# A change to a kernel

A Trainium2 kernel in Tile. Each change is traced through the code before it is run; then its result is given, and at the end why.

## The inputs

From the reference program:

~~~python
kernel_name = 'mk_adj_seq_d1_adj_256_870abe'
def setup_inputs(seed: int = 0):
    np.random.seed(seed)
    _w = jnp.asarray
    def _rec_inputs():
        import jax
        import jax.numpy as jnp
        _gk = jax.random.key(seed)
        x = -9.806e-05 + 1 * jax.random.normal(jax.random.fold_in(_gk, 1), (16, 1024, 256), jnp.float32)
        _a = jax.random.bernoulli(jax.random.fold_in(_gk, 2), 0.00390625, (1024, 1024))
        _a = jnp.logical_or(_a, jnp.swapaxes(_a, -1, -2))
        _a = jnp.logical_or(_a, jnp.eye(1024, dtype=bool))
        _af = _a.astype(jnp.float32)
        _af = _af * jax.random.uniform(jax.random.fold_in(_gk, 3), (1024, 1024), jnp.float32, 0.05, 0.189921)
        adj = _af
        return x, adj
    x, adj = _rec_inputs()
    def _L0_gnn_setup():
        import jax, jax.numpy as jnp
        import numpy as np
        B, C, D = (16, 128, 256)
        key = jax.random.key(seed)
        ks = jax.random.split(key, 12)
        s = 0.05
        return {'h_t': jax.random.normal(ks[0], (B, C, D), jnp.float32), 'A_a': jax.random.normal(ks[1], (C, C), jnp.float32) * s, 'A_m': jax.random.normal(ks[2], (C, C), jnp.float32) * s, 'W1': jax.random.normal(ks[3], (2 * D, D), jnp.float32) * s, 'b1': jax.random.normal(ks[4], (D,), jnp.float32) * s, 'W2': jax.random.normal(ks[5], (D, 1), jnp.float32) * s, 'b2': jax.random.normal(ks[6], (1,), jnp.float32) * s, 'Wa': jax.random.normal(ks[7], (D, D), jnp.float32) * s, 'ba': jax.random.normal(ks[8], (D,), jnp.float32) * s, 'Wm': jax.random.normal(ks[9], (D, D), jnp.float32) * s, 'bm': jax.random.normal(ks[10], (D,), jnp.float32) * s, 'beta1': jnp.float32(1.0), 'beta2': jnp.float32(1.0), 'beta3': jnp.float32(1.0)}
    _L0_gnn_all = _L0_gnn_setup()
    _L0_gnn_in = {k: v for k, v in _L0_gnn_all.items() if k in ('W1', 'b1', 'W2', 'b2', 'Wa', 'ba', 'Wm', 'bm', 'beta1', 'beta2', 'beta3', )}
    del _L0_gnn_all
    return {
        "x": x,
        "adj": adj,
        "L0_gnn_W1": _L0_gnn_in["W1"],
        "L0_gnn_b1": _L0_gnn_in["b1"],
        "L0_gnn_W2": _L0_gnn_in["W2"],
        "L0_gnn_b2": _L0_gnn_in["b2"],
        "L0_gnn_Wa": _L0_gnn_in["Wa"],
        "L0_gnn_ba": _L0_gnn_in["ba"],
        "L0_gnn_Wm": _L0_gnn_in["Wm"],
        "L0_gnn_bm": _L0_gnn_in["bm"],
        "L0_gnn_beta1": _L0_gnn_in["beta1"],
        "L0_gnn_beta2": _L0_gnn_in["beta2"],
        "L0_gnn_beta3": _L0_gnn_in["beta3"],
    }
~~~

## The kernel

This version passes the check below.

~~~python
from contextlib import ExitStack
import concourse.bass as bass
import concourse.tile as tile
from concourse import bass_isa, mybir
from concourse._compat import with_exitstack
FP = mybir.dt.float32
FR = mybir.dt.float32r
I32 = mybir.dt.int32
AF = mybir.ActivationFunctionType
ALU = mybir.AluOpType
AX = mybir.AxisListType
P = 128
@with_exitstack
def kernel_body(
    ctx: ExitStack,
    tc: tile.TileContext,
    x: bass.AP,
    xT: bass.AP,
    adj: bass.AP,
    adjT: bass.AP,
    W1: bass.AP,
    b1: bass.AP,
    W2: bass.AP,
    b2: bass.AP,
    Wa: bass.AP,
    ba: bass.AP,
    Wm: bass.AP,
    bm: bass.AP,
    beta1: bass.AP,
    beta2: bass.AP,
    beta3: bass.AP,
    out: bass.AP,
):
    nc = tc.nc
    B, N, D = x.shape
    NT = N // P
    DC = D // P
    GB = 4
    NG = B // GB
    GD = GB * D
    W = 64
    NW = P // W
    TW = 5
    E = TW * P
    S = 24
    V = 32
    HALVES = [[0], [0], [0, 1], [1], [1]]
    OFF = [0, V, 2 * V, 4 * V, 5 * V, 6 * V]
    RC = 5 + S
    BIG = float(N * N)
    assert D == 256 and DC == 2 and NW == 2 and S % 8 == 0
    const = ctx.enter_context(tc.tile_pool(name="const", bufs=1))
    dram = ctx.enter_context(tc.tile_pool(name="dram", bufs=1, space=bass.MemoryType.DRAM))
    table = [dram.tile([N, 2 * GD], FP, name=f"table{g}") for g in range(NG)]
    adj_flat = adjT.rearrange("v (u one) -> (v u) one", one=1)
    x_rows = x.rearrange("b n d -> n b d")
    xT_rows = xT.rearrange("b (c p) n -> p (b c) n", p=P)
    def load_rows(src, n, name):
        t = const.tile([P, n], FP, name=name)
        nc.scalar.dma_start(t, bass.AP(tensor=src.tensor, offset=src.offset, ap=[[0, P], [1, n]]))
        return t
    def load_weights(src, name):
        t = const.tile([P, DC, D], FP, name=name)
        nc.scalar.dma_start(t, src.rearrange("(c p) k -> p c k", p=P))
        return t
    w_u = load_weights(W1[0:D], "w_u")
    w_v = load_weights(W1[D:2 * D], "w_v")
    b1_b = load_rows(b1, D, "b1_b")
    w2_b = load_rows(W2, D, "w2_b")
    b2_b = load_rows(b2, 1, "b2_b")
    def fixed(shape, name, dt=FP):
        return const.tile(shape, dt, name=name)
    ones = fixed([P, 2], "ones")
    nc.vector.memset(ones[:, 0:1], 1.0)
    nc.vector.memset(ones[:, 1:2], -1.0)
    ukey = fixed([P, N], "ukey")
    nc.vector.tensor_tensor_scan(ukey, ones[:, 0:1].to_broadcast([P, N]), ones[:, 1:2].to_broadcast([P, N]),
                                 float(N + 1), ALU.mult, ALU.add)
    upto = fixed([P, E], "upto")
    nc.vector.tensor_scalar(upto, ukey[:, :E], -1.0, float(N), ALU.mult, ALU.add)
    rows32 = fixed([P, 32], "rows32")
    nc.vector.transpose(rows32, upto[:, :32])
    row = rows32[:, 0:1]
    for q in range(1, P // 32):
        sl = slice(32 * q, 32 * q + 32)
        nc.vector.tensor_scalar(row[sl], row[sl], float(32 * q), None, ALU.add)
    late = fixed([P, 1], "late")
    nc.vector.tensor_scalar(late, row, float(W), None, ALU.is_ge)
    soon = fixed([P, 1], "soon")
    nc.vector.tensor_scalar(soon, row, float(W), None, ALU.is_lt)
    inw = fixed([P, 1], "inw")
    nc.vector.scalar_tensor_tensor(inw, late, -float(W), row, ALU.mult, ALU.add)
    upper = fixed([P, 1], "upper")
    nc.vector.tensor_scalar(upper, inw, float(V), None, ALU.is_ge)
    lower = fixed([P, 1], "lower")
    nc.vector.tensor_scalar(lower, inw, float(V), None, ALU.is_lt)
    MID = TW // 2
    until = fixed([P, 1], "until")
    nc.vector.tensor_scalar(until, upper, float((TW - 1 - MID) * P), float((MID + 1) * P), ALU.mult, ALU.add)
    since = fixed([P, 1], "since")
    nc.vector.tensor_scalar(since, upper, float(MID * P), None, ALU.mult)
    base = fixed([P, 1], "base")
    nc.vector.tensor_scalar(base, upper, float(E), None, ALU.mult)
    ahead = fixed([P, P], "ahead")
    below = fixed([P, P], "below")
    hv = fixed([P, 2 * NW, 1], "hv")
    for q in range(2 * NW):
        nc.vector.tensor_tensor(hv[:, q, :], late if q // 2 else soon, upper if q % 2 else lower, ALU.mult)
    nc.vector.memset(below, 0.0)
    for q in range(2 * NW):
        c = slice(q * V, (q + 1) * V)
        nc.vector.tensor_scalar(ahead[:, c], upto[:, c], row, hv[:, q, :], ALU.is_le if q % 2 else ALU.is_gt, ALU.mult)
        if q % 2:
            nc.vector.tensor_scalar(ahead[:, c], ahead[:, c], -1.0, None, ALU.mult)
            nc.vector.tensor_copy(below[:, c], hv[:, q - 1, :].to_broadcast([P, V]))
    slot_of = fixed([P, NW, TW], "slot_of")
    for w in range(NW):
        nc.vector.tensor_scalar(slot_of[:, w, :], upto[:, :TW], float(P), row, ALU.mult, ALU.add)
    swap = fixed([P, P], "swap", FR)
    for w in range(NW):
        nc.vector.tensor_scalar(swap[:, w * W:(w + 1) * W], upto[:, (1 - w) * W:(2 - w) * W], row, None, ALU.is_equal)
    ident = fixed([P, P], "ident")
    nc.vector.tensor_scalar(ident, upto[:, :P], row, None, ALU.is_equal)
    place = fixed([P, 2, V], "place")
    nc.vector.tensor_copy(place.rearrange("p k v -> p (k v)"), upto[:, :W])
    slot, nth = upto, upto[:, :S]
    unit = fixed([P, P], "unit", FR)
    nc.vector.tensor_scalar(unit, upto[:, :P], 0.0, None, ALU.is_ge)
    edge = fixed([P, 1], "edge")
    nc.vector.tensor_scalar(edge, inw, 0.0, None, ALU.is_equal)
    def spread(parts, v):
        nc.vector.tensor_copy(parts, v)
        nc.vector.tensor_tensor(parts[W:], v[W:], parts[W:].bitcast(FP), ALU.subtract)
        nc.vector.tensor_scalar(parts, parts.bitcast(FP), edge, None, ALU.mult)
    b1_p = fixed([P, D], "b1_p", FR)
    spread(b1_p, b1_b)
    bias_p = fixed([P, D], "bias_p", FR)
    uidx = const.tile([P, NT * NW, TW], I32, name="uidx")
    vidx = const.tile([P, NT * NW, TW], I32, name="vidx")
    val = const.tile([P, NT * NW, TW], FP, name="val")
    onehot = const.tile([P, NT * NW, OFF[TW]], mybir.dt.bfloat16, name="onehot")
    whose = const.tile([P, NT * NW, E], mybir.dt.uint8, name="whose")
    thr = const.tile([P, NT], FP, name="thr")
    rest = const.tile([P, NT], FP, name="rest")
    nc.gpsimd.memset(val, 0.0)
    turns = const.tile([P, NT + 1], I32, name="turns")
    main = ctx.enter_context(ExitStack())
    gat = main.enter_context(tc.tile_pool(name="gat", bufs=1))
    one = main.enter_context(tc.tile_pool(name="one", bufs=1))
    big = main.enter_context(tc.tile_pool(name="big", bufs=2))
    hts = main.enter_context(tc.tile_pool(name="hts", bufs=NT + 2))
    wk = main.enter_context(tc.tile_pool(name="wk", bufs=3))
    psc = main.enter_context(tc.tile_pool(name="psc", bufs=2, space=bass.MemoryType.PSUM))
    psa = main.enter_context(tc.tile_pool(name="psa", bufs=1, space=bass.MemoryType.PSUM))
    psm = main.enter_context(tc.tile_pool(name="psm", bufs=2, space=bass.MemoryType.PSUM))
    def small(name):
        return psm.tile([P, 512], FP, name="misc")
    def aside(vt):
        return psc.tile([P, GD], FP, name="pc") if vt < EARLY else small("pl")
    def lists(vt):
        key = big.tile([P, N], FP, name="key", bufs=2)
        nc.sync.dma_start(key, adjT[vt * P:(vt + 1) * P, :])
        yield
        R = wk.tile([P, RC], FP, name="R", bufs=2)
        top = R[:, 5:5 + S]
        count = wk.tile([P, 1], FP, name="count", bufs=2)
        unread = one.tile([P, N], mybir.dt.uint8, name="unread")
        nc.vector.scalar_tensor_tensor(key, key, 0.0, ukey, ALU.not_equal, ALU.mult)
        nc.scalar.activation(unread, key, AF.Sign, accum_out=count)
        for s in range(0, S, 8):
            yield
            nc.vector.max(top[:, s:s + 8], key)
            if s + 8 < S:
                nc.vector.scalar_tensor_tensor(key, key, top[:, s + 7:s + 8], key, ALU.is_lt, ALU.mult)
        used = wk.tile([P, S], FP, name="used", bufs=2)
        nc.vector.tensor_scalar(used, top, 0.0, None, ALU.is_gt, ALU.add, accum_out=R[:, 0:1])
        nc.vector.tensor_scalar(R[:, 2:3], row, float(N), float(vt * P * N), ALU.mult, ALU.add)
        nc.vector.memset(R[:, 3:4], 1.0)
        nc.vector.tensor_copy(R[:, 4:5], inw)
        yield
        pw = aside(vt)
        nc.tensor.matmul(pw[:, 0:1], ahead, R[:, 0:1], start=True, stop=True)
        nc.tensor.matmul(pw[:, 1:2], below, R[:, 0:1], start=True, stop=True)
        yield
        first = R[:, 1:2]
        nc.vector.tensor_tensor(first, pw[:, 0:1], base, ALU.add)
        from_ = wk.tile([P, 1], FP, name="from", bufs=2)
        nc.vector.tensor_tensor(from_, pw[:, 1:2], since, ALU.max)
        held = wk.tile([P, 1], FP, name="held", bufs=2)
        nc.vector.tensor_scalar(held, first, -1.0, until, ALU.mult, ALU.add)
        nc.vector.tensor_scalar(held, held, 0.0, R[:, 0:1], ALU.max, ALU.min)
        nc.vector.scalar_tensor_tensor(held, first, from_, held, ALU.is_ge, ALU.mult)
        nc.vector.tensor_tensor(R[:, 0:1], held, first, ALU.add)
        nc.vector.tensor_tensor(rest[:, vt:vt + 1], count, held, ALU.subtract)
        mark = big.tile([P, E], FP, name="made")
        nc.vector.tensor_scalar(mark, slot, R[:, 0:1], None, ALU.is_lt)
        none = wk.tile([P, 1], FP, name="none", bufs=2)
        nc.vector.tensor_scalar(none, held, 0.0, float(N + 1), ALU.is_equal, ALU.mult)
        nc.vector.tensor_scalar(held, held, -1.0, None, ALU.add)
        nc.vector.scalar_tensor_tensor(mark, slot, first, mark, ALU.is_ge, ALU.mult)
        last = wk.tile([P, 1], FP, name="last", bufs=2)
        nc.vector.scalar_tensor_tensor(used, nth, held, top, ALU.is_equal, ALU.mult, accum_out=last)
        nc.vector.tensor_tensor(thr[:, vt:vt + 1], last, none, ALU.add)
        yield
        RR = wk.tile([P, NW, RC], FP, name="RR", bufs=2)
        few = wk.tile([P, E], mybir.dt.uint8, name="few", bufs=2)
        nc.scalar.copy(few, mark)
        for w, mine in enumerate((soon, late)):
            nc.vector.tensor_scalar(RR[:, w, :], R, mine, None, ALU.mult)
            for h in range(2):
                nc.scalar.dma_start(whose[h * W:(h + 1) * W, vt * NW + w, :], few[w * W:(w + 1) * W])
        pe = aside(vt)
        for j in range(TW):
            nc.tensor.matmul(pe[:, j * NW * RC:(j + 1) * NW * RC], mark[:, j * P:(j + 1) * P],
                             RR.rearrange("p w r -> p (w r)"), start=True, stop=True)
        yield
        M = NW * TW
        L = wk.tile([P, M, RC], FP, name="L", bufs=2)
        nc.scalar.copy(L.rearrange("p (w j) r -> p w j r", w=NW),
                       pe[:, :M * RC].rearrange("p (j w r) -> p w j r", w=NW, r=RC))
        yield
        s_of = wk.tile([P, M], FP, name="s_of", bufs=2)
        nc.vector.tensor_tensor(s_of, slot_of.rearrange("p w j -> p (w j)"), L[:, :, 1], ALU.subtract)
        eq = wk.tile([P, M, S], FP, name="eq", bufs=1)
        nc.vector.tensor_tensor(eq, nth.unsqueeze(1).to_broadcast([P, M, S]),
                                s_of.unsqueeze(2).to_broadcast([P, M, S]), ALU.is_equal)
        nc.vector.tensor_tensor(eq, eq, L[:, :, 5:], ALU.mult)
        k_of = wk.tile([P, M], FP, name="k_of", bufs=2)
        nc.vector.tensor_reduce(k_of, eq, AX.X, ALU.add)
        sl = slice(vt * NW, (vt + 1) * NW)
        nc.vector.tensor_scalar(uidx[:, sl].rearrange("p w j -> p (w j)"), k_of, -1.0, float(N), ALU.mult, ALU.add)
        nc.vector.tensor_tensor(k_of, L[:, :, 2], k_of, ALU.subtract)
        nc.vector.scalar_tensor_tensor(k_of, L[:, :, 3], -BIG, k_of, ALU.mult, ALU.add)
        nc.vector.tensor_scalar(vidx[:, sl].rearrange("p w j -> p (w j)"), k_of, BIG + N, None, ALU.add)
        col = L.rearrange("p (w j) r -> p w j r", w=NW)
        for q in range(2):
            j = slice(q * MID, q * MID + MID + 1)
            nc.vector.tensor_tensor(
                onehot[:, sl, q * 3 * V:(q + 1) * 3 * V].rearrange("p w (j v) -> p w j v", j=3),
                place[:, q, :].unsqueeze(1).unsqueeze(1).to_broadcast([P, NW, 3, V]),
                col[:, :, j, 4:5].to_broadcast([P, NW, 3, V]), ALU.is_equal)
        wanted.extend((i, j) for i in range(vt * NW, (vt + 1) * NW) for j in range(TW))
    wanted = []
    def fetch_val(n):
        for i, j in wanted[:n]:
            nc.gpsimd.indirect_dma_start(
                out=val[:, i, j:j + 1], out_offset=None, in_=adj_flat,
                in_offset=bass.IndirectOffsetOnAxis(ap=vidx[:, i, j:j + 1], axis=0),
                bounds_check=N * N - 1, oob_is_err=False)
        del wanted[:n]
    longest = const.tile([P, NT], FP, name="longest")
    def count_rest():
        most = const.tile([P, 1], FP, name="most")
        nc.vector.tensor_reduce(most, longest, AX.X, ALU.max)
        nc.vector.tensor_copy(turns[:, :NT], longest)
        nc.vector.tensor_copy(turns[:, NT:], most)
    due = {}
    def after(step, f):
        due.setdefault(step, []).append(f)
    hTs = {}
    def load_hT(k):
        g, nt = divmod(k, NT)
        hTs[k] = hts.tile([P, GB, DC, P], FP, name="hT")
        nc.sync.dma_start(hTs[k].rearrange("p b c n -> p (b c) n"),
                          xT_rows[:, g * GB * DC:(g + 1) * GB * DC, nt * P:(nt + 1) * P])
    def copy_h(k):
        g, nt = divmod(k, NT)
        nc.scalar.dma_start(table[g][nt * P:(nt + 1) * P, GD:].rearrange("n (b d) -> n b d", b=GB),
                            x_rows[nt * P:(nt + 1) * P, g * GB:(g + 1) * GB, :])
    def half_product(p, hT, wt, h, begun):
        for bb in range(2):
            for i in range(DC):
                nc.tensor.matmul(p[:, bb * D:(bb + 1) * D], hT[:, 2 * h + bb, i, :], wt[:, i, :],
                                 start=(i == 0 and not begun), stop=(i == DC - 1), skip_group_check=begun)
    def add_row(p, parts):
        nc.tensor.matmul(p, unit, parts.unsqueeze(1).to_broadcast([P, 2, D]),
                         start=True, stop=False, skip_group_check=True)
    def rows(k):
        g, nt = divmod(k, NT)
        tab = big.tile([P, GD], FP, name="tab")
        for h in range(2):
            step = yield
            c = slice(2 * h * D, (2 * h + 2) * D)
            p = small("p")
            half_product(p, hTs[k], w_u, h, False)
            nc.scalar.copy(tab[:, c], p)
        after(step + 1, lambda: nc.sync.dma_start(table[g][nt * P:(nt + 1) * P, :GD], tab))
    cuts = {}
    def halves(k):
        X = cuts[k] = big.tile([P, NW, GD], FR, name="X")
        low = one.tile([P, GD], FR, name="low")
        for h in range(2):
            step = yield
            c = slice(2 * h * D, (2 * h + 2) * D)
            p = small("p")
            add_row(p, b1_p)
            half_product(p, hTs[k], w_v, h, True)
            nc.scalar.copy(X[:, 0, c], p)
            after(step + 1, lambda c=c, p=p: nc.vector.tensor_tensor(
                low[:, c], p, X[:, 0, c].bitcast(FP), ALU.subtract))
        yield
        nc.scalar.copy(X[W:, 1, :], X[W:, 0, :].bitcast(FP))
        for h in range(2):
            yield
            c = slice(2 * h * D, (2 * h + 2) * D)
            pl = small("pl")
            nc.tensor.matmul(pl, swap, low[:, c], start=True, stop=True)
            for w in range(NW):
                s = slice((1 - w) * W, (2 - w) * W)
                nc.scalar.copy(X[s, w, c], pl[s])
    NF = 5
    fetched = []
    for i in range(NF):
        t = gat.tile([P, 2 * GD], FP, name=f"fetched{i}")
        nc.gpsimd.memset(t, 0.0)
        fetched.append(t)
    def chain(*gens):
        for gen in gens:
            yield from gen
    EARLY = 3
    engines = mybir.EngineType
    main.enter_context(tc.manual_schedule(
        engines={engines.PE, engines.DVE, engines.Activation, engines.Pool, engines.SP}))
    def do(step):
        for f in due.pop(step, ()):
            f()
    def go(gen, step):
        try:
            gen.send(step)
        except StopIteration:
            pass
    pair = [lists(0), lists(1)]
    next(pair[0])
    load_hT(0)
    next(pair[1])
    load_hT(1)
    made, at = 2, 0
    OP = 2 * NT
    piece = parts = None
    for m in range(OP):
        step = m - OP - 10
        k, h = divmod(m, 2)
        if h == 0:
            if k + 2 < NT:
                load_hT(k + 2)
            copy_h(k)
            piece = rows(k)
            next(piece)
        go(piece, step)
        if m in (4, 5, 6, 10, 11):
            if m == 4:
                parts = halves(0)
                next(parts)
            go(parts, step)
        for _ in range((m + 1) * 10 * EARLY // OP - m * 10 * EARLY // OP):
            i = at % 2 if pair[at % 2] else (at + 1) % 2
            at += 1
            if pair[i] and next(pair[i], 0) == 0:
                pair[i] = lists(made) if made < EARLY else None
                made += 1
                if pair[i]:
                    next(pair[i])
                if made == 3:
                    fetch_val(2)
        do(step)
        if m == OP - 6:
            w_a = load_weights(Wa, "w_a")
            w_m = load_weights(Wm, "w_m")
            bias = load_rows(bm, D, "bias")
            ba_b = load_rows(ba, D, "ba_b")
            be1 = load_rows(beta1, 1, "be1")
            be2 = load_rows(beta2, 1, "be2")
            be3 = load_rows(beta3, 1, "be3")
    for i in range(2):
        for _ in pair[i] or ():
            pass
    do(-10)
    load_hT(NT)
    copy_h(NT)
    def scale_late():
        nc.vector.tensor_scalar(ba_b, ba_b, be2, None, ALU.mult)
        nc.vector.scalar_tensor_tensor(bias, bias, be3, ba_b, ALU.mult, ALU.add)
        spread(bias_p, bias)
        nc.vector.tensor_scalar(w_a, w_a, be2, None, ALU.mult)
        nc.vector.tensor_scalar(w_m, w_m, be3, None, ALU.mult)
    after(3, scale_late)
    T = TW * NW
    BS = NG * NT
    def where(n):
        k, s = divmod(n, T)
        g, vt = divmod(k, NT)
        w, j = divmod(s, TW)
        return k, g, vt, w, j
    marks, pcs, accs, evs, hbs, LTs, lefts = {}, {}, {}, {}, {}, {}, {}
    def fetch(n):
        k, g, vt, w, j = where(n)
        nc.gpsimd.indirect_dma_start(
            out=fetched[n % NF], out_offset=None, in_=table[g],
            in_offset=bass.IndirectOffsetOnAxis(ap=uidx[:, vt * NW + w, j:j + 1], axis=0),
            bounds_check=N - 1, oob_is_err=False)
    def load_mark(q):
        marks[q] = big.tile([P, E], FR, name="mark")
        nc.scalar.copy(marks[q], whose[:, q % (NT * NW), :])
    def expand(n):
        k, g, vt, w, j = where(n)
        pcs[n] = psc.tile([P, GD], FP, name="pc")
        for h in range(2):
            c = slice(2 * h * D, (2 * h + 2) * D)
            nc.tensor.matmul(pcs[n][:, c], marks[n // TW][:, j * P:(j + 1) * P], cuts[k][:, w, c],
                             start=True, stop=True)
    def left_adj(n):
        k, g, vt, w, j = where(n)
        i = vt * NW + w
        m = len(HALVES[j])
        lefts[n] = wk.tile([P, m, GB, 2, V], FP, name=f"left{m}", bufs=3 if m == 1 else 1)
        nc.scalar.activation(lefts[n][:, :m, :, 0, :],
                             onehot[:, i, OFF[j]:OFF[j + 1]].rearrange("p (q v) -> p q v", q=m).unsqueeze(2)
                             .to_broadcast([P, m, GB, V]), AF.Copy, scale=val[:, i, j:j + 1])
    def gate(n):
        k, g, vt, w, j = where(n)
        t = big.tile([P, GB, D], FP, name="t")
        nc.vector.tensor_tensor(t, fetched[n % NF][:, :GD].rearrange("p (b d) -> p b d", b=GB),
                                pcs.pop(n).rearrange("p (b d) -> p b d", b=GB), ALU.add)
        sc = wk.tile([P, GB], FP, name="sc")
        for b in range(GB):
            nc.vector.scalar_tensor_tensor(t[:, b, :], t[:, b, :], 0.0, w2_b,
                                           ALU.max, ALU.mult, accum_out=sc[:, b:b + 1])
        gt = wk.tile([P, GB], FP, name="gt")
        nc.scalar.activation(gt, sc, AF.Sigmoid, bias=b2_b)
        for b in range(GB):
            m = len(HALVES[j])
            nc.scalar.activation(lefts[n][:, :m, b, 1, :], lefts[n][:, :m, b, 0, :], AF.Copy, scale=gt[:, b:b + 1])
    def aggregate(n):
        k, g, vt, w, j = where(n)
        left, f = lefts.pop(n), fetched[n % NF]
        for i, q in enumerate(HALVES[j]):
            first = j == (MID if q else 0)
            if first:
                accs[q] = psa.tile([P, 2, D], FP, name=f"acc{q}")
            for b in (0, 2, 1, 3):
                half, pair = divmod(b, 2)
                nc.tensor.matmul(accs[q][half * 2 * V:(half + 1) * 2 * V, pair, :],
                                 left[:, i, b].rearrange("p k v -> p (k v)"), f[:, GD + b * D:GD + (b + 1) * D],
                                 start=(first and pair == 0), stop=(j == (TW - 1 if q else MID)),
                                 skip_group_check=True)
    def half_end(n, q):
        evs[q] = one.tile([P, 2, D], FP, name=f"ev{q}")
        nc.scalar.copy(evs[q], accs.pop(q))
    def turn_over(k, w, q, step):
        if w == 0 and q == 0:
            LTs[k] = one.tile([P, 2, DC, 2, 2, P], FP, name="LT")
        LT = LTs[k]
        pt = small("pt")
        ev = evs.pop(q)
        for i in range(4):
            pair, c = divmod(i, DC)
            nc.tensor.transpose(pt[:, i * P:(i + 1) * P], ev[:, pair, c * P:(c + 1) * P], ident)
        v = slice(w * W + q * V, w * W + (q + 1) * V)
        nc.scalar.copy(LT.rearrange("p a c b k v -> p (a c b k) v")[:, :, v], pt.rearrange("p (i v) -> p i v", v=V))
        if not q:
            return
        v = slice(w * W, (w + 1) * W)
        def times_h():
            m = LT.rearrange("p a c b k v -> p (a c) b k v")[:, :, :, 0, v]
            nc.vector.tensor_tensor(m, m, hTs[k].rearrange("p (b a) c n -> p (a c) b n", b=2)[:, :, :, v], ALU.mult)
            if w == NW - 1:
                del hTs[k]
        after(step + 1, times_h)
    def block_end(k):
        g, vt = divmod(k, NT)
        hb = hbs[k]
        for h in range(2):
            for bb in range(2):
                step = yield
                if bb == 0:
                    pz = small("pz")
                    add_row(pz, bias_p)
                for i, wt in enumerate((w_m, w_a)):
                    for c in range(DC):
                        nc.tensor.matmul(pz[:, bb * D:(bb + 1) * D], LTs[k][:, bb, c, h, i, :], wt[:, c, :],
                                         start=False, stop=(i == 1 and c == DC - 1), skip_group_check=True)
            def add(h=h, pz=pz):
                nc.vector.scalar_tensor_tensor(hb[:, 2 * h:2 * h + 2, :], hb[:, 2 * h:2 * h + 2, :], be1,
                                               pz.rearrange("p (b d) -> p b d", b=2), ALU.mult, ALU.add)
            after(step + 1, add)
        after(step + 2, lambda: nc.sync.dma_start(
            out[g * GB:(g + 1) * GB, vt * P:(vt + 1) * P, :].rearrange("b p d -> p b d"), hb))
        del hbs[k], LTs[k]
    more = chain(*[lists(vt) for vt in range(EARLY, NT)])
    end = parts = piece = None
    load_mark(0)
    for n in range(2):
        expand(n)
    left_adj(0)
    for n in range(NF):
        fetch(n)
        fetch_val(2)
    total = BS * T
    for n in range(total + T):
        k, s = divmod(n, T)
        g, vt = divmod(k, NT)
        if s == 0 and k < BS:
            hbs[k] = big.tile([P, GB, D], FP, name="h_blk")
            nc.sync.dma_start(hbs[k], x_rows[vt * P:(vt + 1) * P, g * GB:(g + 1) * GB, :])
        if 1 <= n <= total:
            aggregate(n - 1)
            fetch_val(2)
            if n - 1 + NF < total:
                fetch(n - 1 + NF)
            if n % TW in (0, MID + 1):
                half_end(n - 1, 0 if n % TW else 1)
        if n < total:
            gate(n)
            if n + 1 < total:
                left_adj(n + 1)
        if n % TW == 1 and n // TW + 1 < total // TW:
            load_mark(n // TW + 1)
        do(n)
        if 0 < n < total:
            next(more, None)
        if s == 1 and k > 0:
            turn_over(k - 1, 1, 1, n)
        if s in (3, 4, 5, 6) and 0 < k <= BS:
            if s == 3:
                end = block_end(k - 1)
                next(end)
            go(end, n)
        if s == 7 and k < BS:
            turn_over(k, 0, 0, n)
            turn_over(k, 0, 1, n)
        if s == 9 and k < BS:
            turn_over(k, 1, 0, n)
        if k + 1 < BS and s in (0, 2, 3, 4, 7):
            if s == 0:
                parts = halves(k + 1)
                next(parts)
            go(parts, n)
        if s == 2 and k + NT + 1 < NG * NT:
            load_hT(k + NT + 1)
            copy_h(k + NT + 1)
        if n in (2, 3) or s in (8, 9) and k + NT + 1 < NG * NT:
            if s in (2, 8):
                piece = rows(NT if s == 2 else k + NT + 1)
                next(piece)
            go(piece, n)
        if n + 2 < total:
            expand(n + 2)
        if n == 60:
            nc.gpsimd.partition_all_reduce(longest, rest, P, bass_isa.ReduceOp.max)
            after(n + 12, count_rest)
    assert not due and next(more, None) is None
    main.close()
    any_left = nc.values_load(turns[0:1, NT:NT + 1], min_val=0, max_val=N,
                              skip_runtime_bounds_check_because="a count of at most N")
    with tc.If(any_left > 0):
        with ExitStack() as s2:
            fb = s2.enter_context(tc.tile_pool(name="fb", bufs=1))
            fw = s2.enter_context(tc.tile_pool(name="fw", bufs=2))
            fps = s2.enter_context(tc.tile_pool(name="fps", bufs=1, space=bass.MemoryType.PSUM))
            for vt in range(NT):
                hb = fb.tile([P, B, D], FP, name="fb_h")
                nc.sync.dma_start(hb, x_rows[vt * P:(vt + 1) * P, :, :])
                pvb = fb.tile([P, B, D], FP, name="fb_pv")
                for b in range(B):
                    hT = fw.tile([P, DC, P], FP, name="fb_hT")
                    nc.sync.dma_start(hT, xT_rows[:, b * DC:(b + 1) * DC, vt * P:(vt + 1) * P])
                    pp = fps.tile([P, D], FP, name="fb_pp")
                    for c in range(DC):
                        nc.tensor.matmul(pp, hT[:, c, :], w_v[:, c, :], start=(c == 0), stop=(c == DC - 1))
                    nc.vector.tensor_tensor(pvb[:, b, :], pp, b1_b, ALU.add)
                adj_b = fb.tile([P, N], FP, name="fb_adj")
                nc.sync.dma_start(adj_b, adjT[vt * P:(vt + 1) * P, :])
                key = fb.tile([P, N], FP, name="fb_key")
                nc.vector.scalar_tensor_tensor(key, adj_b, 0.0, ukey, ALU.not_equal, ALU.mult)
                nc.vector.scalar_tensor_tensor(key, key, thr[:, vt:vt + 1], key, ALU.is_lt, ALU.mult)
                am = fb.tile([P, 2, B, D], FP, name="fb_am")
                nc.vector.memset(am, 0.0)
                f = fb.tile([P, 2 * GD], FP, name="fb_f")
                nc.vector.memset(f, 0.0)
                n_turns = nc.values_load(turns[0:1, vt:vt + 1], min_val=0, max_val=N,
                                         skip_runtime_bounds_check_because="a count of at most N")
                with tc.For_i(0, n_turns, 1):
                    top = fw.tile([P, 8], FP, name="fb_top")
                    nc.vector.max(top, key)
                    idx = fw.tile([P, 1], I32, name="fb_idx")
                    nc.vector.tensor_scalar(idx, top[:, 0:1], -1.0, float(N), ALU.mult, ALU.add)
                    v1 = fw.tile([P, 1], FP, name="fb_val")
                    pick = fw.tile([P, N], FP, name="fb_pick", bufs=1)
                    nc.vector.scalar_tensor_tensor(pick, ukey, top[:, 0:1], adj_b, ALU.is_equal, ALU.mult,
                                                   accum_out=v1)
                    nc.vector.scalar_tensor_tensor(key, key, top[:, 0:1], key, ALU.is_lt, ALU.mult)
                    for g in range(NG):
                        nc.gpsimd.indirect_dma_start(
                            out=f, out_offset=None, in_=table[g],
                            in_offset=bass.IndirectOffsetOnAxis(ap=idx, axis=0),
                            bounds_check=N - 1, oob_is_err=False)
                        sc = fw.tile([P, GB], FP, name="fb_sc")
                        for b in range(GB):
                            hid = fw.tile([P, D], FP, name="fb_hid")
                            nc.vector.tensor_tensor(hid, f[:, b * D:(b + 1) * D], pvb[:, g * GB + b, :], ALU.add)
                            nc.vector.scalar_tensor_tensor(hid, hid, 0.0, w2_b, ALU.max, ALU.mult,
                                                           accum_out=sc[:, b:b + 1])
                        wt = fw.tile([P, GB], FP, name="fb_wt")
                        nc.scalar.activation(wt, sc, AF.Sigmoid, bias=b2_b)
                        nc.vector.tensor_scalar(wt, wt, v1, None, ALU.mult)
                        for b in range(GB):
                            hu = f[:, GD + b * D:GD + (b + 1) * D]
                            gb = g * GB + b
                            nc.vector.scalar_tensor_tensor(am[:, 0, gb, :], hu, v1, am[:, 0, gb, :],
                                                           ALU.mult, ALU.add)
                            nc.vector.scalar_tensor_tensor(am[:, 1, gb, :], hu, wt[:, b:b + 1], am[:, 1, gb, :],
                                                           ALU.mult, ALU.add)
                nc.vector.tensor_tensor(am[:, 0], am[:, 0], hb, ALU.mult)
                ob = out[:, vt * P:(vt + 1) * P, :].rearrange("b p d -> p b d")
                nc.sync.dma_start(hb, ob)
                for b in range(B):
                    pt = fps.tile([P, 2, DC, P], FP, name="fb_pt")
                    lt = fw.tile([P, 2, DC, P], FP, name="fb_lt")
                    for k in range(2):
                        for c in range(DC):
                            nc.tensor.transpose(pt[:, k, c, :], am[:, k, b, c * P:(c + 1) * P], ident)
                    nc.vector.tensor_copy(lt, pt)
                    pz = fps.tile([P, D], FP, name="fb_pz")
                    for k, w in enumerate((w_m, w_a)):
                        for c in range(DC):
                            nc.tensor.matmul(pz, lt[:, k, c, :], w[:, c, :],
                                             start=(k == 0 and c == 0), stop=(k == 1 and c == DC - 1))
                    nc.vector.tensor_tensor(hb[:, b, :], pz, hb[:, b, :], ALU.add)
                nc.sync.dma_start(ob, hb)
_W = ["W1", "b1", "W2", "b2", "Wa", "ba", "Wm", "bm", "beta1", "beta2", "beta3"]
_OUTS = [((16, 1024, 256), "float32")]
def kernel(**inputs):
    import numpy as _np
    import concourse.bacc as _bacc
    import concourse.tile as _tile
    from concourse import mybir as _mybir
    from concourse.bass_utils import run_bass_kernel_spmd as _run
    nc = _bacc.Bacc("TRN2", target_bir_lowering=False, num_devices=1)
    x, adj = _np.asarray(inputs["x"]), _np.asarray(inputs["adj"])
    laid = {"x": x, "xT": x.transpose(0, 2, 1), "adj": adj, "adjT": adj.T}
    for name in _W:
        a = _np.asarray(inputs["L0_gnn_" + name])
        laid[name] = a if name in ("W1", "Wa", "Wm") else a.reshape(-1)
    arrays, args = {}, []
    for name, a in laid.items():
        a = _np.ascontiguousarray(a)
        arrays[f"in_{name}_dram"] = a
        args.append(nc.dram_tensor(f"in_{name}_dram", a.shape, _mybir.dt.from_np(a.dtype), kind="ExternalInput").ap())
    for i, (shape, dtype) in enumerate(_OUTS):
        dt = _mybir.dt.from_np(_np.dtype(dtype))
        args.append(nc.dram_tensor(f"out_{i}_dram", shape, dt, kind="ExternalOutput").ap())
    with _tile.TileContext(nc) as tc:
        kernel_body(tc, *args)
    r = _run(nc, [arrays], core_ids=[0])
    return r.results[0]["out_0_dram"]
~~~

## The check

Each version is built for the chip and then run in the instruction-level simulator with its race detector on. The run must end, and the outputs must be finite and agree with the reference within bounds. A version can fail by a data race, a semaphore race, a deadlock, NaN or inf, wrong values, a read of memory that it has not written, or a refusal by the build. The simulator fills memory that was never written with NaN and refuses most reads of bytes that still belong to an earlier tile. Tile gives a tile its slot at its first write; tiles of one tag take their slots in the order in which the code first writes them, while other ready work may be reordered; a deadlock over slots is found when the kernel is built. The race detector takes semaphore waits and drains, with what follows from them, as order. Queue order serves between TensorE's matmuls and transposes, except in the row-tile case below; on another engine it does not order a compute instruction's write after an earlier compute instruction's read, whatever the distance. It also counts as data races, when nothing orders them, two engines on one PSUM bank and 32-partition quadrant, reads included; two matmuls from different row tiles of one tiling mode into one bank and quadrant; and two Pool instructions in which different Q7 cores both read or both write the same 16 partitions, the cores being counted from each operand's start partition. A wait on an engine's compute instruction covers its earlier compute instructions. Most reads of SBUF or PSUM bytes last written under another tensor's name are refused, padding included.

## Change 1, to the kernel above

~~~diff
--- before.py
+++ after.py
@@ -70,6 +70,8 @@
     b2_b = load_rows(b2, 1, "b2_b")
     def fixed(shape, name, dt=FP):
         return const.tile(shape, dt, name=name)
+    zero = fixed([P, 1], "zero")
+    nc.vector.memset(zero, 0.0)
     ones = fixed([P, 2], "ones")
     nc.vector.memset(ones[:, 0:1], 1.0)
     nc.vector.memset(ones[:, 1:2], -1.0)
@@ -156,7 +158,7 @@
     def small(name):
         return psm.tile([P, 512], FP, name="misc")
     def aside(vt):
-        return psc.tile([P, GD], FP, name="pc") if vt < EARLY else small("pl")
+        return psc.tile([P, GD], FP, name="pc") if vt < 2 else small("pl")
     def lists(vt):
         key = big.tile([P, N], FP, name="key", bufs=2)
         nc.sync.dma_start(key, adjT[vt * P:(vt + 1) * P, :])
@@ -192,6 +194,7 @@
         nc.vector.scalar_tensor_tensor(held, first, from_, held, ALU.is_ge, ALU.mult)
         nc.vector.tensor_tensor(R[:, 0:1], held, first, ALU.add)
         nc.vector.tensor_tensor(rest[:, vt:vt + 1], count, held, ALU.subtract)
+        yield
         mark = big.tile([P, E], FP, name="made")
         nc.vector.tensor_scalar(mark, slot, R[:, 0:1], None, ALU.is_lt)
         none = wk.tile([P, 1], FP, name="none", bufs=2)
@@ -201,19 +204,19 @@
         last = wk.tile([P, 1], FP, name="last", bufs=2)
         nc.vector.scalar_tensor_tensor(used, nth, held, top, ALU.is_equal, ALU.mult, accum_out=last)
         nc.vector.tensor_tensor(thr[:, vt:vt + 1], last, none, ALU.add)
-        yield
         RR = wk.tile([P, NW, RC], FP, name="RR", bufs=2)
         few = wk.tile([P, E], mybir.dt.uint8, name="few", bufs=2)
         nc.scalar.copy(few, mark)
         for w, mine in enumerate((soon, late)):
             nc.vector.tensor_scalar(RR[:, w, :], R, mine, None, ALU.mult)
+        yield
+        for w in range(NW):
             for h in range(2):
                 nc.scalar.dma_start(whose[h * W:(h + 1) * W, vt * NW + w, :], few[w * W:(w + 1) * W])
         pe = aside(vt)
         for j in range(TW):
             nc.tensor.matmul(pe[:, j * NW * RC:(j + 1) * NW * RC], mark[:, j * P:(j + 1) * P],
                              RR.rearrange("p w r -> p (w r)"), start=True, stop=True)
-        yield
         M = NW * TW
         L = wk.tile([P, M, RC], FP, name="L", bufs=2)
         nc.scalar.copy(L.rearrange("p (w j) r -> p w j r", w=NW),
@@ -232,6 +235,8 @@
         nc.vector.tensor_tensor(k_of, L[:, :, 2], k_of, ALU.subtract)
         nc.vector.scalar_tensor_tensor(k_of, L[:, :, 3], -BIG, k_of, ALU.mult, ALU.add)
         nc.vector.tensor_scalar(vidx[:, sl].rearrange("p w j -> p (w j)"), k_of, BIG + N, None, ALU.add)
+        wanted.extend((i, j) for i in range(vt * NW, (vt + 1) * NW) for j in range(TW))
+        yield
         col = L.rearrange("p (w j) r -> p w j r", w=NW)
         for q in range(2):
             j = slice(q * MID, q * MID + MID + 1)
@@ -239,7 +244,6 @@
                 onehot[:, sl, q * 3 * V:(q + 1) * 3 * V].rearrange("p w (j v) -> p w j v", j=3),
                 place[:, q, :].unsqueeze(1).unsqueeze(1).to_broadcast([P, NW, 3, V]),
                 col[:, :, j, 4:5].to_broadcast([P, NW, 3, V]), ALU.is_equal)
-        wanted.extend((i, j) for i in range(vt * NW, (vt + 1) * NW) for j in range(TW))
     wanted = []
     def fetch_val(n):
         for i, j in wanted[:n]:
@@ -257,14 +261,17 @@
     due = {}
     def after(step, f):
         due.setdefault(step, []).append(f)
+    order = [(g, vt) for h in range(2) for g in range(2) for vt in range(h * NT // 2, (h + 1) * NT // 2)]
+    again = [(g, vt) for g, vt in order if vt >= NT // 2]
+    order += [(g, vt) for g in range(2, NG) for vt in range(NT)]
     hTs = {}
     def load_hT(k):
-        g, nt = divmod(k, NT)
+        g, nt = k
         hTs[k] = hts.tile([P, GB, DC, P], FP, name="hT")
         nc.sync.dma_start(hTs[k].rearrange("p b c n -> p (b c) n"),
                           xT_rows[:, g * GB * DC:(g + 1) * GB * DC, nt * P:(nt + 1) * P])
     def copy_h(k):
-        g, nt = divmod(k, NT)
+        g, nt = k
         nc.scalar.dma_start(table[g][nt * P:(nt + 1) * P, GD:].rearrange("n (b d) -> n b d", b=GB),
                             x_rows[nt * P:(nt + 1) * P, g * GB:(g + 1) * GB, :])
     def half_product(p, hT, wt, h, begun):
@@ -276,7 +283,7 @@
         nc.tensor.matmul(p, unit, parts.unsqueeze(1).to_broadcast([P, 2, D]),
                          start=True, stop=False, skip_group_check=True)
     def rows(k):
-        g, nt = divmod(k, NT)
+        g, nt = k
         tab = big.tile([P, GD], FP, name="tab")
         for h in range(2):
             step = yield
@@ -284,6 +291,8 @@
             p = small("p")
             half_product(p, hTs[k], w_u, h, False)
             nc.scalar.copy(tab[:, c], p)
+            if h == 1 and k in again:
+                del hTs[k]
         after(step + 1, lambda: nc.sync.dma_start(table[g][nt * P:(nt + 1) * P, :GD], tab))
     cuts = {}
     def halves(k):
@@ -294,7 +303,7 @@
             c = slice(2 * h * D, (2 * h + 2) * D)
             p = small("p")
             add_row(p, b1_p)
-            half_product(p, hTs[k], w_v, h, True)
+            half_product(p, hTs[order[k]], w_v, h, True)
             nc.scalar.copy(X[:, 0, c], p)
             after(step + 1, lambda c=c, p=p: nc.vector.tensor_tensor(
                 low[:, c], p, X[:, 0, c].bitcast(FP), ALU.subtract))
@@ -311,13 +320,9 @@
     NF = 5
     fetched = []
     for i in range(NF):
-        t = gat.tile([P, 2 * GD], FP, name=f"fetched{i}")
-        nc.gpsimd.memset(t, 0.0)
-        fetched.append(t)
-    def chain(*gens):
-        for gen in gens:
-            yield from gen
-    EARLY = 3
+        fetched.append(gat.tile([P, 2 * GD], FP, name=f"fetched{i}"))
+    def clear(i):
+        nc.scalar.copy(fetched[i], zero.to_broadcast([P, 2 * GD]))
     engines = mybir.EngineType
     main.enter_context(tc.manual_schedule(
         engines={engines.PE, engines.DVE, engines.Activation, engines.Pool, engines.SP}))
@@ -329,41 +334,39 @@
             gen.send(step)
         except StopIteration:
             pass
-    pair = [lists(0), lists(1)]
-    next(pair[0])
-    load_hT(0)
-    next(pair[1])
-    load_hT(1)
-    made, at = 2, 0
+    made = [lists(vt) for vt in range(NT)]
+    for i in range(2):
+        next(made[i])
+    turn = [order[i] for i in (*range(2 * NT // 2, 3 * NT // 2), *range(NT // 2))]
+    turn += [(1, vt) for _, vt in turn]
+    for i in range(NT):
+        load_hT(turn[i])
     OP = 2 * NT
+    m = 0
     piece = parts = None
-    for m in range(OP):
-        step = m - OP - 10
-        k, h = divmod(m, 2)
-        if h == 0:
-            if k + 2 < NT:
-                load_hT(k + 2)
-            copy_h(k)
-            piece = rows(k)
-            next(piece)
-        go(piece, step)
-        if m in (4, 5, 6, 10, 11):
-            if m == 4:
+    for t in range(1, 11):
+        step = t - 100
+        do(step)
+        for i in (2, 3, 0, 1):
+            if i < 2 or t >= 5:
+                next(made[i], None)
+        while m < t * OP // 10:
+            if m % 2 == 0:
+                copy_h(turn[m // 2])
+                piece = rows(turn[m // 2])
+                next(piece)
+            go(piece, step)
+            if m % 3 == 0 and m // 3 < NF:
+                clear(m // 3)
+            m += 1
+        if t in (7, 8, 9, 10):
+            if t == 7:
                 parts = halves(0)
                 next(parts)
             go(parts, step)
-        for _ in range((m + 1) * 10 * EARLY // OP - m * 10 * EARLY // OP):
-            i = at % 2 if pair[at % 2] else (at + 1) % 2
-            at += 1
-            if pair[i] and next(pair[i], 0) == 0:
-                pair[i] = lists(made) if made < EARLY else None
-                made += 1
-                if pair[i]:
-                    next(pair[i])
-                if made == 3:
-                    fetch_val(2)
-        do(step)
-        if m == OP - 6:
+            if t == 10:
+                go(parts, step)
+        if t == 8:
             w_a = load_weights(Wa, "w_a")
             w_m = load_weights(Wm, "w_m")
             bias = load_rows(bm, D, "bias")
@@ -371,26 +374,23 @@
             be1 = load_rows(beta1, 1, "be1")
             be2 = load_rows(beta2, 1, "be2")
             be3 = load_rows(beta3, 1, "be3")
+    do(11 - 100)
     for i in range(2):
-        for _ in pair[i] or ():
-            pass
-    do(-10)
-    load_hT(NT)
-    copy_h(NT)
+        load_hT(turn[NT + i])
+        copy_h(turn[NT + i])
     def scale_late():
         nc.vector.tensor_scalar(ba_b, ba_b, be2, None, ALU.mult)
         nc.vector.scalar_tensor_tensor(bias, bias, be3, ba_b, ALU.mult, ALU.add)
         spread(bias_p, bias)
         nc.vector.tensor_scalar(w_a, w_a, be2, None, ALU.mult)
         nc.vector.tensor_scalar(w_m, w_m, be3, None, ALU.mult)
-    after(3, scale_late)
+    after(8, scale_late)
     T = TW * NW
     BS = NG * NT
     def where(n):
         k, s = divmod(n, T)
-        g, vt = divmod(k, NT)
         w, j = divmod(s, TW)
-        return k, g, vt, w, j
+        return k, *order[k], w, j
     marks, pcs, accs, evs, hbs, LTs, lefts = {}, {}, {}, {}, {}, {}, {}
     def fetch(n):
         k, g, vt, w, j = where(n)
@@ -400,7 +400,7 @@
             bounds_check=N - 1, oob_is_err=False)
     def load_mark(q):
         marks[q] = big.tile([P, E], FR, name="mark")
-        nc.scalar.copy(marks[q], whose[:, q % (NT * NW), :])
+        nc.scalar.copy(marks[q], whose[:, order[q // NW][1] * NW + q % NW, :])
     def expand(n):
         k, g, vt, w, j = where(n)
         pcs[n] = psc.tile([P, GD], FP, name="pc")
@@ -462,12 +462,12 @@
         v = slice(w * W, (w + 1) * W)
         def times_h():
             m = LT.rearrange("p a c b k v -> p (a c) b k v")[:, :, :, 0, v]
-            nc.vector.tensor_tensor(m, m, hTs[k].rearrange("p (b a) c n -> p (a c) b n", b=2)[:, :, :, v], ALU.mult)
+            nc.vector.tensor_tensor(m, m, hTs[order[k]].rearrange("p (b a) c n -> p (a c) b n", b=2)[:, :, :, v], ALU.mult)
             if w == NW - 1:
-                del hTs[k]
+                del hTs[order[k]]
         after(step + 1, times_h)
     def block_end(k):
-        g, vt = divmod(k, NT)
+        g, vt = order[k]
         hb = hbs[k]
         for h in range(2):
             for bb in range(2):
@@ -486,8 +486,20 @@
         after(step + 2, lambda: nc.sync.dma_start(
             out[g * GB:(g + 1) * GB, vt * P:(vt + 1) * P, :].rearrange("b p d -> p b d"), hb))
         del hbs[k], LTs[k]
-    more = chain(*[lists(vt) for vt in range(EARLY, NT)])
-    end = parts = piece = None
+    advance = {0: (2, 3), 1: (2,), 2: (3,), 3: (2,), 4: (3,), 5: (2,), 6: (3,), 7: (2,), 8: (3,)}
+    for i in range(4, NT):
+        for o in (0, 4, 5, 6, 7, 8, 9, 11, 13, 15, 17):
+            advance[20 * (i - 3) + o] = (i,)
+    loads = dict(zip((2, 6, 9, 13, 17, 23), turn[NT + 2:]))
+    at = dict(zip((1, 5, 7, 8, 9, 11, 15, 17, 18, 19, 21, 25, 27, 28, 29, 31), (k for k in turn[NT:] for _ in range(2))))
+    loads.update(zip((58, 64, 66, 68, 70, 72, 93, 103), again))
+    loads.update(zip((74, 80, 86, 90, 113, 123, 133, 143), ((2, vt) for vt in range(NT))))
+    at.update(zip((10 * i + s for i in range(7, 15) for s in (8, 9)), ((2, vt) for vt in range(NT) for _ in range(2))))
+    loads.update(zip((173, 183, 193, 203, 206, 209, 214, 223), ((3, vt) for vt in range(NT))))
+    at.update(zip((178, 179, 188, 189, 198, 199, 208, 209, 211, 215, 217, 218, 219, 221, 228, 229),
+                  ((3, vt) for vt in range(NT) for _ in range(2))))
+    begun = set(turn)
+    end = parts = piece = last = None
     load_mark(0)
     for n in range(2):
         expand(n)
@@ -498,8 +510,8 @@
     total = BS * T
     for n in range(total + T):
         k, s = divmod(n, T)
-        g, vt = divmod(k, NT)
         if s == 0 and k < BS:
+            g, vt = order[k]
             hbs[k] = big.tile([P, GB, D], FP, name="h_blk")
             nc.sync.dma_start(hbs[k], x_rows[vt * P:(vt + 1) * P, g * GB:(g + 1) * GB, :])
         if 1 <= n <= total:
@@ -516,8 +528,8 @@
         if n % TW == 1 and n // TW + 1 < total // TW:
             load_mark(n // TW + 1)
         do(n)
-        if 0 < n < total:
-            next(more, None)
+        for i in advance.get(n, ()):
+            next(made[i], None)
         if s == 1 and k > 0:
             turn_over(k - 1, 1, 1, n)
         if s in (3, 4, 5, 6) and 0 < k <= BS:
@@ -535,20 +547,22 @@
                 parts = halves(k + 1)
                 next(parts)
             go(parts, n)
-        if s == 2 and k + NT + 1 < NG * NT:
-            load_hT(k + NT + 1)
-            copy_h(k + NT + 1)
-        if n in (2, 3) or s in (8, 9) and k + NT + 1 < NG * NT:
-            if s in (2, 8):
-                piece = rows(NT if s == 2 else k + NT + 1)
+        if n in loads:
+            load_hT(loads[n])
+            if loads[n] not in begun or n < 30:
+                copy_h(loads[n])
+        if n in at:
+            if at[n] != last:
+                last = at[n]
+                piece = rows(last)
                 next(piece)
             go(piece, n)
         if n + 2 < total:
             expand(n + 2)
-        if n == 60:
+        if n == 100:
             nc.gpsimd.partition_all_reduce(longest, rest, P, bass_isa.ReduceOp.max)
             after(n + 12, count_rest)
-    assert not due and next(more, None) is None
+    assert not due and not hTs and all(next(x, None) is None for x in made)
     main.close()
     any_left = nc.values_load(turns[0:1, NT:NT + 1], min_val=0, max_val=N,
                               skip_runtime_bounds_check_because="a count of at most N")
~~~

### Trace

1. Hunks in order.
 - `zero`: a new [P,1] constant, memset on VectorE.
 - `aside`: only vt<2 uses the psc tag "pc"; vt 2 and up uses `small`, the psm tag "misc".
 - `lists`: the yields move, `pe` and the copy to `L` now share a segment, and `wanted.extend` comes before a new yield.
 - `order`, `again`: a new block order. The keys of `hTs` become (g, vt) tuples, and `rows` deletes the `again` entries.
 - `fetched`: cleared by `clear` on ScalarE.
 - Startup: a loop over t=1..10. The `fetch_val(2)` at `made == 3` is gone.
 - Main loop: the tables `advance`, `loads`, `at`; the all-reduce moves to n=100.

2. Operands of `clear`. `zero` is memset before `nc.scalar.copy(fetched[i], zero.to_broadcast(...))`. It is an SBUF read and an SBUF write on ScalarE. `m % 3 == 0 and m // 3 < NF` gives m=0,3,6,9,12, so all five tiles are cleared before the first gather. Nothing is left unwritten here.

3. Order tables. `order` = (0,0..3),(1,0..3),(0,4..7),(1,4..7),(2,0..7),(3,0..7). `turn` = (0,4..7),(0,0..3),(1,4..7),(1,0..3). Startup makes the rows of all eight g=0 keys, so table[0] is complete. For table[1], the last rows are (1,3) at n=29,31, stored at step 32. The first gather of g=1 is `fetch(40)`, issued at n=36. For table[2], the last rows are at 148,149 with the store at 150, against `fetch(160)` at n=156. For table[3], the rows end at 229 with the store at 230, against `fetch(240)` at 236. All writes precede their gathers.

4. Do the ten hT slots suffice? Startup takes eight, then (1,4) and (1,5) make ten. (1,6) at n=2 reuses (0,4), which `rows` has released. (1,2) at n=17 can take (0,0), last read by `times_h` at 12. (1,3) at 23 can take (0,1), released at 22. In the middle, (1,6) at 93 can take (0,4) of block 8, released at 92. (2,4) at 113 can take the slot released at 112. Late, (3,7) at 223 can take (2,5), released at 222. Each load follows its release, and each `halves` follows its load: (0,4) is loaded at 58 and used at 70.

5. Segments of `lists`, counted by yield: seg1 key DMA; seg2 ends at the yield for s=0; seg3 and seg4 hold the first two `max`; seg5 has the third `max`, `used` and R; seg6 allocates `pw` and issues its two matmuls; seg7 reads `pw` in `first` and `from_`; seg8 makes mark and RR; seg9 has pe and L; seg10 has the indices and `wanted`; seg11 has onehot. That makes eleven. Lists 0 and 1 get one `next` before the loop and ten within it, so they complete at t=10. Lists 4 to 7 get eleven offsets each, the last at n=97, before the all-reduce at 100.

6. Lists 0 and 1: both `pw` are "pc" tiles at t=5, read at t=6. `pe` at t=8 is read by the copy in its own segment. No `expand` has run yet, so two pc slots are enough.

7. Lists 2 and 3: `if i < 2 or t >= 5` gives t=5,6,7,8,9,10, six segments, so both run seg6 at t=10. The later entries agree: `advance` gives list 2 n=0,1,3,5,7 and list 3 n=0,2,4,6,8, five each, to make eleven. Their `pw` comes from `small("pl")`, which always makes the tile named "misc" in psm, `bufs=2`.
 The PSUM sum is psc 2×2 banks, psa two accumulators of one bank, psm 2 banks: 8 of 8.
 So after lists 2 and 3 at t=10, both misc slots hold a `pw` whose only readers are in seg7, in the main loop at n=0.

8. Does anything ask for a misc tile before those reads? At t=10, `while m < t * OP // 10` goes from m=14 to 16, so two `rows` pieces each run `p = small("p")` and `half_product`. `go(parts, step)` then runs twice, and both runs allocate `pl`. The first of these `p` needs a third slot. Older misc tiles are already read and cannot help, for both slots now belong to the two `pw`.

9. Could VectorE read `pw` early and break the wait? `tc.manual_schedule` names PE and DVE; the natural reading is that these engines keep the code's order. After t=10, VectorE's next work is `gate(0)`, which precedes `for i in advance.get(n, ())` in iteration n=0. `gate(0)` reads `pcs[0]`, written by `expand(0)` on TensorE, which stands behind the blocked `rows` matmuls.
 The cycle is: rows' `p` waits for a release of `pw`; that release waits for seg7; seg7 stands behind `gate(0)`; `gate(0)` waits for `expand(0)`; `expand(0)` stands behind rows' `p`.

10. Does the earlier code hold three such tiles too? There `next(more)` puts list 3's `pw` at n=6 and its read at n=7. In later blocks `pz` is held from s=5 to `do` at s=7, and nothing else allocates misc at s=6 after `pw`. At most two were held with no third request, so the earlier rhythm does not share the cycle. In the new main loop, list 4's `pw` at n=28 is read at 29. Beside it are only immediate uses such as a `rows` p, so the main loop is clean and the startup is the place.

11. `halves(0)`: pieces at t=7,8,9 and two at t=10. Each `p` is read by the `low` subtraction in `do` at the start of the next t, before new misc tiles. This holds one slot only briefly.

12. The removed `fetch_val(2)`: nothing now calls it before `left_adj(0)`, which reads `val[:, 0, 0:1]`. The first calls are in the `for n in range(NF)` loop after it. `val` was memset to 0.0 by GpSimd, so the read is defined but stale. The first chunk of block 0 would be weighted by zero, and the aggregate for its destinations in batches 0 to 3 would lose those edges. That would be wrong values, if the kernel ran.

13. Ranking: the misc-slot cycle follows from fixed counts (two slots, two held, a third requested) and is met when the kernel is built. The stale `val` shows only in the simulated output. The one reservation is whether the manual schedule fixes VectorE's order; if it did not, the wrong values of step 12 would remain. The forecast is a deadlock over the PSUM slots of tag "misc" at startup step t=10.

Verdict before the run: it deadlocks (chance of passing: 3 in 100).

### Result

The version deadlocked.

~~~text
DeadlockException: Deadlock detected!
Tile R_303 (needed by I-339, InstMax from kernel.py::174) is waiting for a slot of tag 'R' (without tag= or offset=, a tile's tag is its name) of pool 'wk' (bufs=2); all of that tag's slots are held by R_200, R_205.
Tile misc_388 (needed by I-389, InstMatmult from kernel.py::283) is waiting for a slot of tag 'misc' (without tag= or offset=, a tile's tag is its name) of pool 'psm' (bufs=2); all of that tag's slots are held by misc_371, misc_380.
If the tiles on a line above must be live at the same time, raise bufs= for their tag or give some of them another tag.
  line 666, in kernel: with _tile.TileContext(nc) as tc:
~~~

## Trying a fix

InstMax at line 174 is the first `max` of `lists`, and R_303 is list 2's R. R_200 and R_205 belong to lists 0 and 1. With `for i in (2, 3, 0, 1)` at t=7, list 2's third segment precedes their eighth segments on VectorE, where RR last reads R: VectorE waits for itself. ScalarE then stops at `few`, so misc_371 and misc_380, the two `rows` products of t=7, stay unread and misc_388, from `halves`, waits too. Advancing lists 0 and 1 first is enough, without more slots. Behind it stand steps 7 to 9's cycle at t=10 and step 12's unfetched `val`. The repair also reads both `pw` before the `rows` of t=10, drops the n=0 turn, and restores `fetch_val(2)` before `left_adj(0)`.

~~~diff
--- before.py
+++ after.py
@@ -348,7 +348,10 @@
         step = t - 100
         do(step)
-        for i in (2, 3, 0, 1):
+        for i in (0, 1, 2, 3):
             if i < 2 or t >= 5:
                 next(made[i], None)
+        if t == 10:
+            for i in (2, 3):
+                next(made[i])
         while m < t * OP // 10:
             if m % 2 == 0:
@@ -487,5 +490,5 @@
             out[g * GB:(g + 1) * GB, vt * P:(vt + 1) * P, :].rearrange("b p d -> p b d"), hb))
         del hbs[k], LTs[k]
-    advance = {0: (2, 3), 1: (2,), 2: (3,), 3: (2,), 4: (3,), 5: (2,), 6: (3,), 7: (2,), 8: (3,)}
+    advance = {1: (2,), 2: (3,), 3: (2,), 4: (3,), 5: (2,), 6: (3,), 7: (2,), 8: (3,)}
     for i in range(4, NT):
         for o in (0, 4, 5, 6, 7, 8, 9, 11, 13, 15, 17):
@@ -501,4 +504,5 @@
     begun = set(turn)
     end = parts = piece = last = None
+    fetch_val(2)
     load_mark(0)
     for n in range(2):
~~~

At t=7 the last reads of the two old R tiles now precede list 2's `max`. At t=10 both `pw` tiles are read before any `rows` product asks for a misc slot. Lists 2 and 3 run seven segments at startup and four in the loop, which makes eleven. The first gather of `val` stands before its first read. No tile is added, so space stays the same. The remaining risk is a further slot cycle or race in the new tables. Chance of passing: 80 in 100.

The patched version passed the check.

The pass confirms that nothing waits in a cycle any more and that the values agree; the patched version was not run on a chip. The patch cures the fault for the check. It changes the order only: lists 0 and 1 now go before 2 and 3, at t=10 the two `rows` products wait for the `pw` reads, and the first gather of `val` now stands before its first read. The cycle at t=10 and the stale `val` follow from the code; no run tested either hunk alone.

## Why change 1 failed

A tile takes its slot at its first write, so the last use of the tile before it must not wait for anything behind that write on an ordered engine. Here both are on VectorE, so with the two slots of `R` the last read had to stand earlier; this comes from Tile's slot rule and `manual_schedule`. Before the change, a third list replaced one of `pair` only after that one had ended, so no third `R` was wanted. For `val` the order is the code's: a read traced before the gather sees the memset.

On a chip. The build stops while the instructions are being ordered, so no program exists and nothing reaches a chip.

The trace in hindsight. The forecast was right, but by another cause. Steps 7 to 9 put the stop at t=10 over two `pw` tiles. The message's cycle is over `R` at t=7, and no step counted that tag. The cycle of steps 7 to 9 follows from the code as a second fault (not run alone); the patched version lacks it.

Step 8 is false in "two `rows` pieces each run": m=14 and m=15 drive the two halves of one piece. Step 10 is false in "At most two were held with no third request": in the earlier code `next(more)` puts list 5's `pw` at n=24, where `pz` is held from n=23 to `do` at n=25, and `halves` then asks for `pl`. That wait ends, because `gate(25)`, with `expand(25)` issued at n=23, and the reads behind it need no TensorE work behind that `pl`, so the step's conclusion stands. Step 13 is false in "over the PSUM slots of tag "misc" at startup step t=10": the first wait is over `R`, at t=7.

Step 12's stale `val` holds by the code (not run alone); the patched version calls `fetch_val(2)` before `left_adj(0)`. Step 9's reading of `manual_schedule` was a guess that the result supports.

To carry over. When generators that share pool tags are made to overlap further under a fixed engine order, count for each tag how many tiles are live. For each new tile's first write, check that the last use of the tile it replaces waits for nothing behind that write, directly or through other engines; on the same engine it must stand earlier.
